# A change to a kernel

A Trainium2 kernel in raw Bass. Each change is traced through the code before it is run; then its result is given, and at the end why.

## The inputs

From the reference program:

~~~python
kernel_name = 'mk_conv_seq_d4_conv_nchw512_r4_7381de'
~~~

The reference program's inputs, by name, type and shape:

~~~text
x: float32 [16, 128, 16, 16]
L0_conv_w1: float32 [16, 256]
L0_conv_b1: float32 [16]
L0_conv_w2: float32 [128, 16]
L0_conv_b2: float32 [128]
L1_conv_reduce_w: float32 [64, 128]
L1_conv_reduce_b: float32 [64]
L1_conv_dw_w: float32 [64, 1, 3, 3]
L1_conv_dw_b: float32 [64]
L1_conv_bn_gamma: float32 [64]
L1_conv_bn_beta: float32 [64]
L1_conv_bn_mean: float32 [64]
L1_conv_bn_var: float32 [64]
L1_conv_gate_w1: float32 [8, 64]
L1_conv_gate_b1: float32 [8]
L1_conv_gate_w2: float32 [64, 8]
L1_conv_gate_b2: float32 [64]
L1_conv_temperature: float32 [8, 1, 1]
L1_conv_post_w: float32 [128, 128]
L1_conv_post_b: float32 [128]
L2_conv_gamma: float32 [128]
L2_conv_beta: float32 [128]
L2_conv_w_qkv: float32 [384, 128]
L2_conv_b_qkv: float32 [384]
L2_conv_w_proj: float32 [128, 128]
L2_conv_b_proj: float32 [128]
L3_conv_Wq: float32 [128, 128, 3, 3]
L3_conv_Wk: float32 [128, 128, 3, 3]
L3_conv_Wv: float32 [128, 128, 3, 3]
L3_conv_Wc: float32 [128, 128, 3, 3]
L3_conv_gamma: float32 [128]
L3_conv_beta: float32 [128]
~~~

## The kernel

This version passes the check below. Parts that the changes do not touch are left out, as marked.

~~~python
from contextlib import ExitStack
import numpy as np
import concourse.bass as bass
from concourse import mybir
N, C, H, W = 16, 128, 16, 16
HW = H * W
PAIRS = N // 2
PX = 2 * HW
P = 128
CH = HW // P
HID0 = 2 * C // 16
MID = C // 2
HID1 = MID // 8
HEADS = 8
DH = C // HEADS
SLOT = 32
QUADS = HEADS * SLOT // P
TAPS = 9
PE_TAPS = 4
PW = W + 2
MIXES = 4
KH = 3
KC = KH * C
WC = MIXES * KC
POS = (2, 0, 1, 3)
HT = W // 2
GC = C // 32
# ... lines 28 to 31 left out
L3_SCALE = float(1.0 / np.sqrt(np.float32(C)))
FAR = -1e30
EARLY = ("sum_x", "energy", "e_min", "att0", "att0_inv", "att0t", "o0", "diff0", "hid0", "z0", "se", "x1", "red",
         "taps0", "taps1", "taps2", "tap0", "tap1", "tap2", "tap3", "tap4", "tapsum")
PE_SLOTS = {"hid1": 3, "z1": 4, "energy": 4, "xht": 5, "dft": 7, "att0t": 7, "o0": 8, "dot1": 9, "even": 11,
            "hid0": 13, "filt": 12, "z0": 14, "patt": 14, "y1": 15, "gsum": 17, "red": 19}
ACT_SLOTS = {"xr": 0, "hid1": 3, "z1": 4, "sum_x": 5, "att0": 6, "att0t": 7, "ab": 7, "o0": 11, "even": 11, "att1": 11,
             "hid0": 13, "filt": 13, "z0": 14, "red": 19, "xn": 20}
DVE_SLOTS = {"n2m": 1, "xh": 3, "xht": 5, "e_min": 5, "att0_inv": 7, "logit1": 9, "att1_n": 12, "gate": 12, "post_att": 14,
             "se": 16, "x2": 16, "x1": 17, "gvar": 17, "xn": 19, "xn_low": 21, "taps0": 20, "taps1": 21, "taps2": 22}
POOL_SLOTS = {"rn": 1, "squares": 8, "diff0": 14, "grstd": 18}
# ... lines 43 to 58 left out
BUSY_AHEAD, BUSY_EVEN, BUSY_PAIR_1 = 13, 2, {s: 3 for s in range(13)}
BUSY_PAIR_0 = {1: 6, 2: 6, 3: 6, 4: 6, **{s: 3 for s in range(5, 16)}, 16: 6, 17: 6, 18: 6, 19: 6}
PE_FIRST = (("energy", 0, 2), ("bias", 0, 3), ("att0t", 0, 3), ("o0", 0, 8), ("hid0", 0, 2), ("z0", 0, 3),
            ("energy", 1, 0), ("red", 0, 4), ("taps", 0, 0), ("att0t", 1, 2), ("o0", 1, 0), ("hid1", 0, 3),
            ("z1", 0, 0), ("hid0", 1, 4), ("xht", 0, 2), ("z0", 1, 0), ("dft", 0, 2), ("dot1", 0, 0),
            ("even", 0, 0), ("red", 1, 0), ("filt", 0, 3), ("patt", 0, 4), ("y1", 0, 0), ("taps", 1, 2),
            ("gsum", 0, 22))
ACT_FIRST = (("sum_x", 0), ("att0", 0), ("att0t", 0), ("o0", 0), ("hid0", 0), ("z0", 0), ("tap_w", 0), ("red", 0), ("att0", 1),
             ("sum_x", 1), ("att0t", 1), ("xr", 0), ("hid1", 0), ("o0", 1), ("z1", 0), ("hid0", 1), ("z0", 1), ("ab", 0), ("red", 1),
             ("even", 0), ("att1", 0), ("filt", 0), ("wqk", 0), ("xn", 0))
DVE_FIRST = (("e_min", 0), ("fixed", 0), ("att0_inv", 0), ("bias", 0), ("se", 0), ("x1", 0), ("e_min", 1), ("taps0", 0), ("taps1", 0), ("att0_inv", 1),
             ("n2m", 0), ("xh", 0), ("xht", 0), ("gate", 0), ("se", 1), ("x1", 1), ("logit1", 0), ("tap0", 1), ("tap1", 1),
             ("att1_n", 0), ("tap2", 1), ("post_att", 0), ("tap3", 1), ("tap4", 1), ("wqk", 0), ("x2", 0), ("gvar", 0), ("tapsum", 1),
# ... lines 72 to 78 stand in the diff
UNITS_END = (2, 3, 3, 3, 7)
LAG = 1
OUT_SLOT = 2 * HEADS + 2
F32 = mybir.dt.float32
F32R = mybir.dt.float32r
ALU = mybir.AluOpType
ACT = mybir.ActivationFunctionType
X = mybir.AxisListType.X
XY = mybir.AxisListType.XY
SMALL = [("ident", P), ("lo_rows", 1), ("hi_rows", 1), ("one_row", 1), ("sign_b", 1),
         ("w1x", HID0), ("w1o", HID0), ("w2", C), ("b1", 1), ("b2", 1),
         ("reduce_w", MID), ("reduce_b", 1), ("dw", TAPS), ("dw_b", 1), ("bn_gamma", 1), ("bn_beta", 1),
         ("bn_mean", 1), ("bn_var", 1), ("gb1", 1), ("gb2", 1), ("bq", QUADS), ("bv", 1), ("bproj", 1),
         ("wproj", C),
         ("gw1", 2 * HID1), ("gw2", P), ("fwd", CH * 2 * P), ("mask1", P), ("mask3", P), ("pixel3", GPX), ("group", P),
         ("mean_all", P), ("inv_aa", HW), ("inv_bb", HW), ("inv_ab", HW), ("even_a", HW), ("even_b", HW),
         ("temp", 1), ("post1", C), ("post2", C), ("post_b", 1), ("combine", 2 * SLOT),
         ("gn_gamma", 1), ("gn_beta", 1), ("wq", QUADS * P), ("wk", QUADS * P),
         ("bk", QUADS), ("wv", C), ("ln_gamma", 1), ("ln_beta", 1)]
# ... lines 98 to 103 left out
def program(nc, x, x_px, small, convs, out):
    with ExitStack() as ctx:
        def sb(name, shape, dt=F32):
            return ctx.enter_context(nc.sbuf_tensor(name, shape, dt))
        def sem(name):
            return ctx.enter_context(nc.semaphore(name))
# ... lines 110 to 113 left out
        w_stage = sb("w_stage", [P, TAPS * C])
        w_hi = sb("w_hi", [P, 3, WC], F32R)
        w_lo = sb("w_lo", [P, 3, WC], F32R)
        neg_b2 = sb("neg_b2", [P, 1])
        neg_gb2 = sb("neg_gb2", [P, 1])
        bn_scale = sb("bn_scale", [P, 1])
        bn_shift = sb("bn_shift", [P, 1])
        bn_tmp = sb("bn_tmp", [P, 2])
        bq_lo = sb("bq_lo", [P, QUADS])
        proj_bias = sb("proj_bias", [P, 1])
        pow_half = sb("pow_half", [P, N])
        ones_r = sb("ones_r", [P, P], F32R)
        x_in = sb("x_in", [P, 2, HW])
# ... lines 127 to 134 stand in the diff
        z0 = sb("z0", [P, 2])
        z0p = sb("z0p", [P, 2])
        se = sb("se", [P, 2])
        x1 = sb("x1", [P, 2, HW])
        red = sb("red", [P, H + 2, PW])
        xr = sb("xr", [P, HW])
        att0_t = sb("att0_t", [P, 2, C])
        sum_xr = sb("sum_xr", [P, 1])
        n2 = sb("n2", [P, 1])
        n2m = sb("n2m", [P, 1])
        rn = sb("rn", [P, 1])
        nrm = sb("nrm", [P, 1])
        xh_ab = sb("xh_ab", [P, 2 * HW])
        xh = xh_ab[:, 0:HW]
        ab = xh_ab[:, HW:2 * HW].rearrange("p (r f) -> p r f", r=2)
        x_t = sb("x_t", [P, 2, CH, C])
        xh_t = sb("xh_t", [P, CH, P])
        att0 = sb("att0", [P, 2, C])
# ... lines 153 to 196 left out
        x2_res = sb("x2_res", [P, 2, HW])
        h_c = sb("h_c", [P, 2, HW])
        x3_pair = sb("x3_pair", [P, 2, HW])
        windows = sb("windows", [P, 2, MIXES, H, HT])
        win_0 = sb("win_0", [P, 2, MIXES, 2, H + 2, HT], F32R)
        win_1 = sb("win_1", [P, 2, MIXES, 2, H + 2, HT], F32R)
        win_hi = [w[:, 0, :, :, :, :] for w in (win_0, win_1)]
        win_lo = [w[:, 1, :, :, :, :] for w in (win_0, win_1)]
        xn_hi, xn_lo = [win_1[:, part, :, 0, 1:H + 1, :].rearrange("p a h t -> p a (h t)") for part in range(2)]
        first = sb("first", [P, 2, HW])
        qkv3 = [sb(n, [P, N * HW]) for n in ("q3", "k3", "v3")]
        c3 = x1[:, :, :].rearrange("p m x -> p (m x)")
        small3 = ab_sq[:, :, :].rearrange("p r f -> p (r f)").rearrange("p (k t) -> p k t", t=HW // GPX)
# ... lines 210 to 219 stand in the diff
        x3_back = qkv3[0]
        act3 = [t[:, :, :].rearrange("p m (h w) -> p m h w", w=W) for t in (x1, x2)]
        windows3 = [t.rearrange("p (a m h t) -> p a m h t", a=MIXES, m=2, t=HT) for t in
                    (prob_flat[:, 0:2 * MIXES * H * HT],
                     nmax2[:, :, :, :, :].rearrange("p s k q c -> p (s k q c)"))]
        y = qkv3[2]
        sum3 = sb("sum3", [P, 2, 2, N])
        tm3 = sb("tm3", [P, N])
        tmv3 = sb("tmv3", [P, 2, N])
        var3 = sb("var3", [P, N])
        rstd3 = sb("rstd3", [P, N])
        la = sb("la", [P, N])
        lma = sb("lma", [P, N])
# ... lines 233 to 236 left out
        ST_BANK = (3, 4)
        O_BANK = 5
        S2_BANK = 6
        CONV = 7
        def h_bank(m):
            return (S2_BANK, S_BANK)[m]
        def s_bank(n):
            if n % 2 == 0:
                return S2_BANK
            return O_BANK if n < HEADS else S_BANK
        def head_of(n):
            return n % HEADS if n < HEADS else n % HEADS ^ 2
        def s_before(n):
            return max([k + 1 for k in range(n) if s_bank(k) == s_bank(n)], default=0)
        cst_loaded, cst2_loaded, x_loaded = sem("cst_loaded"), sem("cst2_loaded"), sem("x_loaded")
        wst_loaded = sem("wst_loaded")
        w_mixed, w_halved, w_split_hi, w_split = sem("w_mixed"), sem("w_halved"), sem("w_split_hi"), sem("w_split")
        pool_set, vec_set, vec_pre, bias_mm = sem("pool_set"), sem("vec_set"), sem("vec_pre"), sem("bias_mm")
        bn_pow, table_loaded = sem("bn_pow"), sem("table_loaded")
        xt_loaded, energy_done, e_min_done = sem("xt_loaded"), sem("energy_done"), sem("e_min_done")
        att0_exp, att0_inv_done, att0t_done, att0t_copied = sem("att0_exp"), sem("att0_inv_done"), sem("att0t_done"), sem("att0t_copied")
        o0_done, o0_scaled, diff0_done, sum_x_done = sem("o0_done"), sem("o0_scaled"), sem("diff0_done"), sem("sum_x_done")
        hid0_done, hid0_relu, z0_done, z0_exp = sem("hid0_done"), sem("hid0_relu"), sem("z0_done"), sem("z0_exp")
        z0_chain, x1_done = sem("z0_chain"), sem("x1_done")
        tap_weights, pe_taps = sem("tap_weights"), sem("pe_taps")
        red_done, red_copied, dw_tap, xr_done, n2_done = sem("red_done"), sem("red_copied"), sem("dw_tap"), sem("xr_done"), sem("n2_done")
        n2m_done, rn_done, xh_done = sem("n2m_done"), sem("rn_done"), sem("xh_done")
        hid1_done, hid1_relu, z1_done, z1_exp, z1_chain = sem("hid1_done"), sem("hid1_relu"), sem("z1_done"), sem("z1_exp"), sem("z1_chain")
        xht_done, xht_copied, dft_done, ab_copied = sem("xht_done"), sem("xht_copied"), sem("dft_done"), sem("ab_copied")
        b_signed_done, squares_done = sem("b_signed_done"), sem("squares_done")
        dot1_done, even_done, filt_done = sem("dot1_done"), sem("even_done"), sem("filt_done")
        logit1_done, nmax1_done, att1_exp, att1_chain = sem("logit1_done"), sem("nmax1_done"), sem("att1_exp"), sem("att1_chain")
# ... lines 269 to 273 left out
        wqk_high, wqk_low, xn_high, xn_low = sem("wqk_high"), sem("wqk_low"), sem("xn_high"), sem("xn_low")
# ... lines 275 to 300 left out
        def conv_bank(j, g):
            if isinstance(j, int) and j == PAIRS - 1 and g % 2:
                return ST_BANK[0]
            if isinstance(j, int) and j == PAIRS - 2 and g in (3, 5):
                return S2_BANK
            if g == 4 and not (isinstance(j, int) and j > PAIRS - 3):
                return ST_BANK[0]
            return CONV
        def is_pair(i, k):
            return isinstance(i, int) and i == k
        def first_block(i):
            return x3_pair if is_pair(i, 1) else x1
        def taps_sum(i):
            return first[:, 0, :] if is_pair(i, 1) else even[:, :]
        def chain_bank(what, i):
            if is_pair(i, 0):
                return bank[{"xht": 3, "dft": 4, "dot1": 3, "even": CONV, "filt": 4, "patt": 3}.get(what, 1)]
# ... lines 318 to 323 stand in the diff
            return [(what, early if what in EARLY else late) for what, at in table.items()
                    if at == s and (early if what in EARLY else late) is not None]
        def conv_steps(kind, j, cj, s):
            if cj is None:
                return []
            if isinstance(j, int) and j == PAIRS - 1:
                now = EVENTS_LAST[kind]
            else:
                now = EVENTS[kind]
            steps = [(cj - 1, EVENTS[kind][s + SLOTS])] if s + SLOTS in EVENTS[kind] and not (isinstance(cj, int) and cj == 0) else []
            return steps + ([(cj, now[s])] if s in now else [])
        def make_windows(dve, src, dst):
            even, odd = src[:, :, :, 0:W:2], src[:, :, :, 1:W:2]
            dve.tensor_scalar(dst[:, 0, :, :, 0:1], odd[:, :, :, 0:1], -1.0, None, ALU.mult)
            dve.tensor_tensor(dst[:, 0, :, :, 1:HT], odd[:, :, :, 0:HT - 1], odd[:, :, :, 1:HT], ALU.subtract)
            half = dve.tensor_tensor(dst[:, 1, :, :, :], even, odd, ALU.add)
            dve.tensor_tensor(dst[:, 2, :, :, :], odd, even, ALU.subtract)
            dve.tensor_copy(dst[:, 3, :, :, HT - 1:HT], even[:, :, :, HT - 1:HT])
            return half, dve.tensor_tensor(dst[:, 3, :, :, 0:HT - 1], even[:, :, :, 0:HT - 1], even[:, :, :, 1:HT],
                                           ALU.subtract)
        def halves(t):
            return t[:, :, :].rearrange("p m (e k) -> p m e k", e=2)
        def after(eng, s, value):
            if not (isinstance(value, int) and value <= 0):
                eng.wait_ge(s, value)
        x_d = x.rearrange("n c h w -> c n (h w)")
        out_d = out.rearrange("n c h w -> c n (h w)")
        block = ctx.enter_context(nc.Block())
        @block.sync
        def _(sp):
            sp.dma_start(x_t[:, :, :, :], x_px[:, 0:2, :, :]).then_inc(xt_loaded, 16)
            sp.dma_start(x_in[:, :, :], x_d[:, 0:2, :]).then_inc(x_loaded, 16)
# ... lines 356 to 364 stand in the diff
                sp.wait_ge(o0_done, i)
                sp.wait_ge(sum_x_done, i)
                sp.wait_ge(diff0_done, i)
                sp.dma_start(x_in[:, :, :], x_d[:, bass.ds(2 * i, 2), :]).then_inc(x_loaded, 16)
            def store_x3(j):
                sp.wait_ge(x3_done, 2 * j + 2)
                sp.dma_start(out_d[:, bass.ds(2 * j, 2), :], x3_pair[:, :, :]).then_inc(x3_kept, 16)
            load_weights(0)
            load_x(1)
            load_x(2)
            load_weights(1)
            load_weights(2)
            load_x(3)
            load_weights(3)
            store_x3(0)
            with sp.Fori(4, PAIRS) as i:
# ... lines 381 to 384 left out
            sp.wait_ge(x3_kept, 16 * PAIRS)
            sp.wait_ge(tot3_done, BATCHES)
            sp.dma_start(x3_back[:, :].rearrange("p (n x) -> p n x", x=HW), out_d).then_inc(x3_back_in, 16)
            with sp.Fori(0, PAIRS) as i:
                sp.wait_ge(y_done, 2 * i + 2)
                sp.dma_start(out_d[:, bass.ds(2 * i, 2), :], y[:, bass.ds(i * PX, PX)]
                             .rearrange("p (m x) -> p m x", m=2)).then_inc(y_stored, 16)
            sp.wait_ge(y_stored, 16 * PAIRS)
        @block.gpsimd
        def _(pool):
            pool.memset(pow_half[:, :], -0.5).then_inc(pool_set, 1)
            pool.memset(red[:, :, :], 0.0).then_inc(pool_set, 1)
            pool.memset(win_0[:, :, :, :, :, :].bitcast(F32), 0.0).then_inc(pool_set, 1)
            pool.memset(nmax2[:, :, :, :, :], 0.0).then_inc(pool_set, 1)
            pool.wait_ge(vec_pre, 1)
            pool.wait_ge(pool_set, 1)
# ... lines 401 to 408 stand in the diff
                pool.tensor_tensor(u2, u1, g[1], ALU.subtract).then_inc(w_mixed, 1)
                pool.wait_ge(w_mixed, 3 * k + 2)
# ... lines 411 to 420 stand in the diff
                if what == "diff0":
                    pool.wait_ge(o0_scaled, 2 * i + 2)
                    pool.wait_ge(x_loaded, 16 * i + 16)
                    pool.tensor_tensor(diff0[:, :, :], x_in[:, :, :], o0[:, :, :], ALU.subtract).then_inc(diff0_done, 1)
                if what == "rn":
                    pool.wait_ge(n2m_done, i + 1)
                    pool.tensor_tensor(rn[:, :], n2m[:, :], pow_half[:, 0:1], ALU.pow).then_inc(rn_done, 1)
                if what == "squares":
                    pool.wait_ge(ab_copied, i + 1)
                    pool.tensor_tensor(b_signed[:, :], ab[:, 1, :], c("sign_b").to_broadcast([P, P]),
                                       ALU.mult).then_inc(b_signed_done, 1)
                    pool.tensor_tensor(ab_sq[:, :, :], ab[:, :, :], ab[:, :, :], ALU.mult).then_inc(squares_done, 1)
                    pool.tensor_tensor(a_times_b[:, :], ab[:, 0, :], ab[:, 1, :], ALU.mult).then_inc(squares_done, 1)
                if what == "grstd":
                    pool.wait_ge(gvar_done, i + 1)
                    pool.tensor_tensor(grstd[:, :], gvar[:, :], pow_half[:, 0:2], ALU.pow).then_inc(grstd_done, 1)
            def residual(i):
                pool.wait_ge(x2_done, 2 * i + 2)
                after(pool, x3_done, 2 * i)
                pool.tensor_tensor(x2_res[:, :, :].rearrange("p m x -> p (m x)"),
                                   x2[:, :, :].rearrange("p m x -> p (m x)"),
                                   proj_bias[:, :].to_broadcast([P, PX]), ALU.add).then_inc(x2_res_done, 1)
            def first_sum(j, w):
                pool.wait_ge(first_copied, 3 * j + w + 1)
                pool.tensor_tensor(first[:, 0, :], first[:, 0, :], first[:, 1, :], ALU.add).then_inc(first_summed, 1)
            def slots(j, late=None, early=None, cj=None):
# ... lines 447 to 457 stand in the diff
                        stage(what, i)
            pool.wait_ge(pool_set, 5)
            pool.memset(v_t[:, :, :, :, DH:DH + 1], 1.0).then_inc(pool_set, 1)
            pool.memset(win_1[:, :, :, :, :, :].bitcast(F32), 0.0).then_inc(pool_set, 1)
# ... lines 462 to 467 stand in the diff
                slots(i - 2, i - 1, i, i - 3)
            slots(PAIRS - 2, PAIRS - 1, None, PAIRS - 3)
            slots(PAIRS - 1, None, None, PAIRS - 2)
            first_sum(PAIRS - 2, 2)
            for w in range(3):
                first_sum(PAIRS - 1, w)
            for b in range(BATCHES):
                pool.wait_ge(att3_normed, b // (BATCHES // 2) + 1)
                if b >= 2:
                    pool.wait_ge(att3t_done, b - 1)
                pool.tensor_tensor(att3_n[b % 2].rearrange("p (t n x) -> p (t n) x", n=N, x=GPX),
                                   c3[:, b * BATCH * N:(b + 1) * BATCH * N].unsqueeze(2).to_broadcast([P, BATCH * N, GPX]),
                                   c("pixel3").unsqueeze(1).to_broadcast([P, BATCH * N, GPX]),
# ... lines 481 to 484 left out
            def low_half(i, s, h):
                pool.wait_ge(last_high, 4 * i + 2 * s + h + 1)
                for m in range(2):
                    ins = pool.tensor_tensor(win_lo[s][:, 2 * h:2 * h + 2, m, 1:H + 1, :],
                                             windows3[s][:, 2 * h:2 * h + 2, m, :, :],
                                             win_hi[s][:, 2 * h:2 * h + 2, m, 1:H + 1, :].bitcast(F32), ALU.subtract)
                ins.then_inc(last_low, 1)
            pool.wait_ge(last_low, 2)
            low_half(0, 1, 0)
            low_half(0, 1, 1)
            with pool.Fori(1, PAIRS // 2) as i:
                for s in range(2):
                    low_half(i, s, 0)
                    low_half(i, s, 1)
        @block.scalar
# ... lines 500 to 511 stand in the diff
                               bank[S_BANK][:, :].rearrange("p (n d) -> p n d", d=DH), ACT.Copy).then_inc(v_copied, 1)
            def ones_rows(i):
                for q in range(QUADS):
                    act.wait_ge(qk_low, 4 * i + QUADS + q + 1)
                    act.activation(k_lo[:, q, :], k_lo[:, q, :].bitcast(F32), ACT.Identity, scale=c("hi_rows"),
                                   bias=c("one_row")).then_inc(k_rows, 1)
            def window_high(j, m):
                k = win_slot(j)
                if k == 0:
                    after(act, group_done, GROUPS * j)
                act.wait_ge(win_done, 2 * j + m + 1)
                act.activation(win_hi[k][:, :, m, 1:H + 1, :], windows[:, m, :, :, :], ACT.Copy).then_inc(win_high, 1)
            def first_copy(j, w):
# ... lines 525 to 527 left out
                act.activation(first[:, :, :].rearrange("p a x -> p (a x)"), bank[conv_bank(j, 2 * w)][:, :],
                               ACT.Copy).then_inc(first_copied, 1)
            def stage(what, i):
                if what == "sum_x":
                    act.wait_ge(x_loaded, 16 * i + 16)
                    for m in range(2):
                        ins = act.activation(x_junk[:, m, :], x_in[:, m, :], ACT.Copy, accum_out=sum_x[:, m:m + 1])
                    ins.then_inc(sum_x_done, 1)
                if what == "att0":
                    act.wait_ge(e_min_done, i + 1)
                    for m in range(2):
                        act.activation(att0[:, m, :], bank[0][:, m * C:(m + 1) * C], ACT.Exp, bias=e_min[:, m:m + 1],
                                       scale=-1.0, accum_out=att0_sum[:, m:m + 1]).then_inc(att0_exp, 1)
                if what == "att0t":
                    act.wait_ge(att0t_done, i + 1)
                    act.activation(att0_t[:, :, :], bank[0][:, 2 * C:4 * C], ACT.Copy).then_inc(att0t_copied, 1)
                if what == "o0":
# ... lines 545 to 547 left out
                    for m in range(2):
                        act.activation(o0[:, m, :], bank[0][:, m * HW:(m + 1) * HW], ACT.Identity,
                                       scale=att0_inv[:, m:m + 1], accum_out=sum_o0[:, m:m + 1]).then_inc(o0_scaled, 1)
                if what == "hid0":
                    act.wait_ge(hid0_done, i + 1)
                    act.activation(hid0[:, :], bank[0][0:HID0, 0:2], ACT.Relu, bias=c("b1", HID0),
                                   scale=1.0 / HW).then_inc(hid0_relu, 1)
                if what == "z0":
                    act.wait_ge(z0_done, i + 1)
                    act.activation(z0[:, :], bank[0][:, 2:4], ACT.Exp, bias=neg_b2[:, :], scale=-1.0).then_inc(z0_exp, 1)
                if what == "red":
                    act.wait_ge(red_done, i + 1)
                    after(act, dw_tap, TAPS * i)
                    act.activation(red[:, 1:H + 1, 1:W + 1], chain_bank(what, i)[:, 0:HW].rearrange("p (h w) -> p h w", w=W),
                                   ACT.Identity, bias=c("reduce_b")).then_inc(red_copied, 1)
                if what == "xr":
                    act.wait_ge(dw_tap, TAPS * i + TAPS)
                    act.activation(xr[:, :], taps_sum(i), ACT.Relu, bias=bn_shift[:, :],
                                   scale=bn_scale[:, :], accum_out=sum_xr[:, :]).then_inc(xr_done, 1)
                    act.wait_ge(xr_done, i + 1)
                    act.activation(sq_junk[:, :], xr[:, :], ACT.Square, accum_out=n2[:, :]).then_inc(n2_done, 1)
                if what == "xn":
                    act.wait_ge(xn_done, 5 * i + 3)
                    for m in range(2):
                        act.activation(xn_hi[:, CH * m:CH * m + CH, :], x2[:, m, :].rearrange("p (k x) -> p k x", k=CH), ACT.Identity, bias=gb[:, m:m + 1],
                                       scale=ga[:, m:m + 1]).then_inc(xn_high, 1)
                if what == "hid1":
                    act.wait_ge(hid1_done, i + 1)
                    act.activation(hid1[:, :], bank[1][0:2 * HID1, HW:HW + 1], ACT.Relu, bias=c("gb1", 2 * HID1),
                                   scale=1.0 / HW).then_inc(hid1_relu, 1)
                if what == "z1":
                    act.wait_ge(z1_done, i + 1)
                    act.activation(z1[:, :], bank[1][:, HW + 1:HW + 2], ACT.Exp, bias=neg_gb2[:, :],
                                   scale=-1.0).then_inc(z1_exp, 1)
                if what == "ab":
                    act.wait_ge(dft_done, i + 1)
                    act.activation(ab[:, :, :], chain_bank("dft", i)[:, HW:HW + 2 * P], ACT.Copy).then_inc(ab_copied, 1)
                if what == "even":
                    act.wait_ge(even_done, i + 1)
                    act.activation(even[:, :], chain_bank(what, i)[:, 0:HW], ACT.Copy).then_inc(even_copied, 1)
# ... lines 588 to 591 left out
                if what == "filt":
                    act.wait_ge(filt_done, i + 1)
                    act.wait_ge(z1_chain, 3 * i + 3)
                    act.activation(filt[:, :], chain_bank(what, i)[:, HW:2 * HW], ACT.Identity, scale=fscale[:, :]).then_inc(filt_scaled, 1)
            def o2_copy(j, g):
                act.wait_ge(pv_done, 2 * QUADS * j + g + 1)
                after(act, ot_done, 2 * j + g // QUADS)
                act.activation(o2[:, g % QUADS, :], bank[O_BANK][:, g % QUADS * HW:(g % QUADS + 1) * HW],
                               ACT.Copy).then_inc(o2_copied, 1)
            def h_copy(j, m):
                act.wait_ge(ht_done, 2 * j + m + 1)
                act.activation(h_c[:, m, :], bank[h_bank(m)][:, 0:HW], ACT.Copy).then_inc(ht_copied, 1)
            def qk_high_parts(i, what):
                for q in range(QUADS):
                    if what == "q":
                        act.wait_ge(qk_done, 4 * i + q + 1)
                        act.activation(q_hm[:, q, :], bank[FRONT[q]][:, :], ACT.Identity, bias=bq_lo[:, q:q + 1],
                                       scale=c("lo_rows")).then_inc(qk_high, 1)
                    else:
                        act.wait_ge(qk_done, 4 * i + QUADS + q + 1)
                        act.activation(k_hi[:, q, :], bank[ST_BANK[q]][:, :], ACT.Identity,
                                       bias=c("bk")[:, q:q + 1]).then_inc(qk_high, 1)
            def slots(j, late=None, early=None, cj=None):
                for s in range(SLOTS):
                    n = s - HEADS
                    before = not (isinstance(j, int) and j == 0)
                    if s == V_SLOT:
                        values(j)
                    if s == HEADS_SLOT and before:
# ... lines 621 to 629 stand in the diff
                        if n % 4 == 0:
                            after(act, pv_done, 2 * QUADS * j + n // 4 - 1)
                        for x in (n, n + 1):
                            act.wait_ge(st_done, 2 * HEADS * j + x + 1)
                            act.activation(prob[:, x // 4 % 2, x % 4, :, :], bank[ST_BANK[x % 2]][:, :], ACT.Exp,
                                           scale=L2_SCALE).then_inc(st_exp, 1)
                    if n > 4 and n % 4 == LAG:
                        o2_copy(j, n // 4 - 1)
                    if s == OUT_SLOT + 1:
                        h_copy(j, 0)
                    if s == OUT_SLOT + 4 and late is None:
                        window_high(j, 0)
                    for what, i in parts(ACT_SLOTS, s, early, late):
# ... lines 643 to 652 left out
            for what, i in ACT_FIRST:
# ... lines 654 to 657 left out
                if what == "tap_w":
                    for t in range(PE_TAPS):
                        act.activation(tap_w[:, t, :], c("ident"), ACT.Copy,
                                       scale=c("dw")[:, TAPS - PE_TAPS + t:TAPS - PE_TAPS + t + 1]).then_inc(tap_weights, 1)
                if what == "wqk":
                    act.wait_ge(cst2_loaded, 16)
                    act.activation(wqk_hi[:, :], wqk, ACT.Copy).then_inc(wqk_high, 1)
# ... lines 665 to 678 left out
            act.activation(ident_r, c("ident"), ACT.Copy).then_inc(mask3_ready, 1)
            act.activation(mask3_r, c("mask3"), ACT.Copy).then_inc(mask3_ready, 1)
            for w in range(3):
                first_copy(PAIRS - 1, w)
            def v3t_copy(b):
                act.wait_ge(v3t_done, b + 1)
                act.activation(v3_t[:, b, :, :], bank[2 + b % 2][:, :], ACT.Copy).then_inc(v3t_copied, 1)
            def exponentials(h):
                act.wait_ge(soft3_chain, 4 * h + 2)
                b = h * BATCHES // 2
                act.activation(compact(b, BATCHES // 2), compact(b, BATCHES // 2), ACT.Exp,
                               scale=L3_SCALE).then_inc(att3_exp, 1)
# ... lines 691 to 694 left out
            for b in range(BATCHES + 1):
                if b < BATCHES:
                    act.wait_ge(att3t_done, b + 1)
                    act.activation(att3_t[:, batch(b)], bank[4 + b % 2][:, :], ACT.Copy).then_inc(att3t_copied, 1)
# ... lines 699 to 701 left out
                if a >= 0:
# ... lines 703 to 705 left out
                    act.activation(virt[:, batch(a)], bank[6 + a % 2][:, :], ACT.Copy).then_inc(virt_copied, 1)
                    act.activation(sq3[a % 2], bank[6 + a % 2][:, :], ACT.Square).then_inc(sq3_done, 1)
            def last_inputs(i, s):
                after(act, last_win, 4 * i + 2 * s - 2)
                if isinstance(i, int) and i == 0:
                    act.wait_ge(ln_ready, s + 1)
                for m in range(2):
                    n = 4 * i + 2 * s + m
                    act.activation(act3[s][:, m, :, :].rearrange("p h (t e) -> p h e t", e=2),
                                   tiled(virt)[:, bass.ds(n, 1), :, :].rearrange("p n (h e) t -> p (n h) e t", e=2),
                                   ACT.Relu, bias=lb[:, bass.ds(n, 1)], scale=la[:, bass.ds(n, 1)]).then_inc(act3_done, 1)
                after(act, last_conv, 2 * i + s - 1)
                for h in range(2):
                    act.wait_ge(last_win, 4 * i + 2 * s + h + 1)
                    for m in range(2):
                        ins = act.activation(win_hi[s][:, 2 * h:2 * h + 2, m, 1:H + 1, :],
                                             windows3[s][:, 2 * h:2 * h + 2, m, :, :], ACT.Copy)
# ... lines 723 to 729 left out
        def _(dve):
            dve.memset(ones_r[:, :].bitcast(F32), 1.0).then_inc(vec_set, 1)
            def fixed():
# ... lines 733 to 737 left out
                dve.tensor_tensor(bn_shift[:, :], c("dw_b"), c("bn_mean"), ALU.subtract).then_inc(vec_pre, 1)
# ... lines 739 to 746 left out
            def stage(what, i):
                if what == "e_min":
                    dve.wait_ge(energy_done, i + 1)
                    dve.tensor_reduce(e_min[:, :], bank[0][:, 0:2 * C].rearrange("p (m c) -> p m c", m=2), X,
# ... lines 751 to 759 left out
                if what == "x1":
# ... lines 761 to 764 left out
                    for m in range(2):
                        dve.scalar_tensor_tensor(first_block(i)[:, m, :], diff0[:, m, :], se[:, m:m + 1], o0[:, m, :],
                                                 ALU.mult, ALU.add).then_inc(x1_done, 1)
                if what in EARLY and what.startswith("tap"):
                    dve.wait_ge(red_copied, i + 1)
                    row = int(what[-1]) if what[:4] == "taps" and what != "tapsum" else None
                    shared = isinstance(i, int) and i < 2
                    dwa = taps_sum(i).rearrange("p (h w) -> p h w", w=W)
                    steps = range(3 * row, min(3 * row + 3, TAPS - PE_TAPS) if shared else 3 * row + 3) if row is not None else \
                        () if what == "tapsum" else (int(what[-1]),)
                    for t in steps:
# ... lines 776 to 779 left out
                        else:
                            dve.wait_ge(dw_tap, TAPS * i + t)
                            dve.scalar_tensor_tensor(dwa, tap, wt, dwa, ALU.mult,
                                                     ALU.add).then_inc(dw_tap, 1)
                    if what == "tapsum" or what == "taps1" and shared:
                        dve.wait_ge(pe_taps, i + 1)
                        dve.wait_ge(dw_tap, TAPS * i + TAPS - PE_TAPS)
# ... lines 787 to 805 left out
                if what == "logit1":
                    if isinstance(i, int) and i == 0:
# ... lines 808 to 818 left out
                if what == "post_att":
                    dve.wait_ge(patt_done, i + 1)
                    dve.wait_ge(xh_done, 2 * i + 2)
                    dve.tensor_scalar(post_att[:, :], chain_bank("patt", i)[:, 0:C], nrm[:, :], None, ALU.mult).then_inc(patt_copied, 1)
# ... lines 823 to 838 left out
                if what == "gvar":
# ... lines 840 to 844 left out
                    dve.scalar_tensor_tensor(gvar[:, :], gmv[:, :, 1], 1e-5, gm2[:, :], ALU.add,
                                             ALU.subtract).then_inc(gvar_done, 1)
# ... lines 847 to 857 left out
                if what == "xn_low":
                    dve.wait_ge(xn_done, 5 * i + 5)
                    dve.wait_ge(xn_high, 2 * i + 2)
                    dve.tensor_tensor(xn_lo, xn[:, :, :].rearrange("p m (k x) -> p (m k) x", k=CH), xn_hi.bitcast(F32),
                                      ALU.subtract).then_inc(xn_low, 1)
            def qk_low_parts(i, what, quads=range(QUADS)):
                for q in quads:
                    if what == "q":
                        dve.wait_ge(qk_high, 4 * i + q + 1)
                        dve.scalar_tensor_tensor(q_hl[:, q, :], bank[FRONT[q]][:, :], c("bq")[:, q:q + 1],
                                                 q_hm[:, q, :].bitcast(F32), ALU.add, ALU.subtract).then_inc(qk_low, 1)
                    else:
                        dve.wait_ge(qk_high, 4 * i + QUADS + q + 1)
                        dve.scalar_tensor_tensor(k_lo[:, q, :], bank[ST_BANK[q]][:, :], c("bk")[:, q:q + 1],
                                                 k_hi[:, q, :].bitcast(F32), ALU.add, ALU.subtract).then_inc(qk_low, 1)
# ... lines 873 to 905 left out
            def window_low(j, m):
                k = win_slot(j)
                dve.wait_ge(win_high, 2 * j + m + 1)
                dve.tensor_tensor(win_lo[k][:, :, m, 1:H + 1, :], windows[:, m, :, :, :],
                                  win_hi[k][:, :, m, 1:H + 1, :].bitcast(F32), ALU.subtract).then_inc(win_low, 1)
            def join(j, w):
                second = bank[conv_bank(j, 2 * w + 1)]
                out = tiled(qkv3[w])[:, bass.ds(2 * j, 2), :, :].rearrange("p n (h e) t -> p n h e t", e=2)
                dve.wait_ge(first_summed, 3 * j + w + 1)
                dve.wait_ge(group_done, GROUPS * j + 2 * w + 2)
                dve.tensor_tensor(first[:, 1, :], first[:, 1, :], second[:, 0:HW], ALU.subtract).then_inc(join_chain, 1)
                for e in range(2):
                    if e:
                        dve.wait_ge(join_chain, 3 * j + w + 1)
                    ins = dve.tensor_tensor(out[:, :, :, e, :], first[:, e, :].rearrange("p (n h t) -> p n h t", n=2, t=HT),
                                            second[:, e * HW:(e + 1) * HW].rearrange("p (n h t) -> p n h t", n=2, t=HT),
                                            (ALU.add, ALU.subtract)[e])
                ins.then_inc(joined, 1)
            def slots(j, late=None, early=None, cj=None):
                before = not (isinstance(j, int) and j == 0)
                for s in range(SLOTS):
# ... lines 927 to 934 left out
                    if s in WINDOW_SLOTS and before:
                        make_window(j - 1, WINDOW_SLOTS.index(s))
                    if s == ADD_SLOT and before:
                        add_x2(j - 1, 1)
                    if s in LOW_SLOTS and before:
                        window_low(j - 1, LOW_SLOTS.index(s))
# ... lines 941 to 952 left out
            for what, i in DVE_FIRST:
# ... lines 954 to 958 left out
                if what == "wqk":
                    dve.wait_ge(wqk_high, 1)
                    dve.tensor_tensor(wqk_lo[:, :], wqk, wqk_hi[:, :].bitcast(F32), ALU.subtract).then_inc(wqk_low, 1)
# ... lines 962 to 980 left out
            def shift3(h):
# ... lines 982 to 986 left out
                dve.tensor_tensor(part, part, max3[:, cols].unsqueeze(2).to_broadcast([P, BATCHES // 2 * BATCH, N]),
                                  ALU.subtract).then_inc(soft3_chain, 1)
# ... lines 989 to 997 left out
            def sums(b):
                if b >= 2:
                    dve.wait_ge(tot3_done, b - 1)
                for k, (source, ready) in enumerate(((virt[:, batch(b)], virt_copied), (sq3[b % 2], sq3_done))):
# ... lines 1002 to 1023 left out
            dve.scalar_tensor_tensor(var3[:, :], tmv3[:, 1, :], 1e-5, tm3[:, :], ALU.add, ALU.subtract).then_inc(var3_done, 1)
# ... lines 1025 to 1037 left out
            def first_low(h):
                dve.wait_ge(last_high, h + 1)
                for m in range(2):
                    ins = dve.tensor_tensor(win_lo[0][:, 2 * h:2 * h + 2, m, 1:H + 1, :],
                                            windows3[0][:, 2 * h:2 * h + 2, m, :, :],
                                            win_hi[0][:, 2 * h:2 * h + 2, m, 1:H + 1, :].bitcast(F32), ALU.subtract)
                ins.then_inc(last_low, 1)
            def last_join(i, s):
# ... lines 1046 to 1058 left out
                dve.tensor_tensor(odd, odd, m2, ALU.subtract).then_inc(last_chain, 1)
# ... lines 1060 to 1062 left out
                dve.tensor_tensor(odd, odd, m3, ALU.subtract).then_inc(y_done, 1)
# ... lines 1064 to 1077 left out
        def _(pe):
            mm, tr = pe.matmul, pe.transpose
            ident = c("ident")
            def product(w, slot, dst, g, k):
                hi, lo = conv_weights(w)
                mix, row = 2 * (g % 2) + k // KH, k % KH
                o = POS[mix] * KC + row * C
                hi, lo = hi[:, o:o + C], lo[:, o:o + C]
                x_hi, x_lo = [t[slot][:, mix, :, row:row + H, :] for t in (win_hi, win_lo)]
                dst = dst[:, k // KH * HW:(k // KH + 1) * HW]
                mm(dst, hi, x_hi, start=(row == 0), stop=False)
                mm(dst, hi, x_lo, start=False, stop=False)
                return mm(dst, lo, x_hi, start=False, stop=(row == KH - 1))
            def first_mix(w, slot, dst, j):
                hi, lo = conv_weights(w)
                o = POS[0] * KC
                for row in range(KH):
                    x_hi = win_hi[slot][:, 0, :, row:row + H, :]
                    mm(dst[:, 0:HW], hi[:, o + row * C:o + row * C + C], x_hi, start=(row == 0), stop=False)
                    mm(dst[:, 0:HW], lo[:, o + row * C:o + row * C + C], x_hi, start=False, stop=False)
                pe.wait_ge(win_low, 2 * j + 2)
                for row in range(KH):
                    mm(dst[:, 0:HW], hi[:, o + row * C:o + row * C + C], win_lo[slot][:, 0, :, row:row + H, :],
# ... lines 1101 to 1105 left out
            def stage(what, i):
                if what == "energy":
# ... lines 1108 to 1110 left out
                    for m in range(2):
                        for q in range(CH):
                            ins = mm(bank[0][:, m * C:(m + 1) * C], x_t[:, m, q, :], x_t[:, m, q, :],
                                     start=(q == 0), stop=(q == CH - 1))
                    ins.then_inc(energy_done, 1)
                if what == "att0t":
                    pe.wait_ge(att0_exp, 2 * i + 2)
                    for m in range(2):
                        ins = tr(bank[0][:, (2 + m) * C:(3 + m) * C], att0[:, m, :], ident)
                    ins.then_inc(att0t_done, 1)
                if what == "o0":
# ... lines 1122 to 1141 left out
                if what == "hid1":
                    if isinstance(i, int) and i == 0:
# ... lines 1144 to 1182 left out
                if what == "patt":
# ... lines 1184 to 1186 left out
                    mm(chain_bank(what, i)[:, 0:C], att1_n[:, :], c("post1"), start=True, stop=True).then_inc(patt_done, 1)
                if what == "y1":
# ... lines 1189 to 1192 left out
                    pe.wait_ge(z0_exp, i + 1 if isinstance(i, int) and i == PAIRS - 1 else i + 2)
# ... lines 1194 to 1202 left out
            def project(i, what, quads=range(QUADS), early=None):
                x_hi, x_lo = xn_hi, xn_lo
                if what == "q":
                    if isinstance(i, int) and i == 0:
# ... lines 1207 to 1211 left out
                if what in "qk":
                    w_at = "qk".index(what) * QUADS * P
# ... lines 1214 to 1222 left out
                    if what == "q":
                        pe.wait_ge(xn_low, i + 1)
                        for q in quads:
                            mm(dst[q], wqk_hi[:, q * P:(q + 1) * P], x_lo, start=False, stop=True).then_inc(qk_done, 1)
                if what == "v":
                    after(pe, h_scaled, 2 * i)
                    for m in range(2):
                        for k in range(CH):
                            o = (m * CH + k) * C
                            ins = mm(bank[S_BANK][:, o:o + C], xn[:, m, k * P:(k + 1) * P], c("wv"), start=True, stop=True)
# ... lines 1233 to 1321 left out
            def heads_t(j, m):
                pe.wait_ge(h_scaled, 2 * j + m + 1)
                if m and not (isinstance(j, int) and j == PAIRS - 1):
# ... lines 1325 to 1331 left out
            def convolve(j, u0, u1):
                last_pair = isinstance(j, int) and j == PAIRS - 1
                for u in range(u0, u1):
# ... lines 1335 to 1339 left out
                    if k == 0 and g % 2 == 0 and isinstance(j, int) and j == 0:
                        pe.wait_ge(w_split, g // 2 + 1)
# ... lines 1342 to 1364 left out
            def slots(j, late=None, early=None, cj=None):
                before = not (isinstance(j, int) and j == 0)
                now = CONV_LAST if late is None else CONV_NOW
                units = sum(now)
                left = cj is not None and not (isinstance(cj, int) and cj == 0)
# ... lines 1370 to 1422 left out
            def taps(i):
                pe.wait_ge(tap_weights, PE_TAPS)
                pe.wait_ge(red_copied, i + 1)
                after(pe, dw_tap, TAPS * i)
                for k in range(PE_TAPS):
                    t = TAPS - PE_TAPS + k
# ... lines 1429 to 1444 left out
            pe.wait_ge(w_split, 3)
# ... lines 1446 to 1453 left out
            q3, k3, v3 = qkv3
# ... lines 1455 to 1466 left out
            def v3_transposed(b):
# ... lines 1468 to 1471 left out
                for g in range(BATCH):
                    ins = tr(bank[2 + b % 2][:, g * C:(g + 1) * C], v3[:, tile(b, g)], ident)
# ... lines 1474 to 1511 left out
            pe.wait_ge(w_split, 4)
# ... lines 1513 to 1524 left out
def constants():
# ... lines 1526 to 1531 left out
    t["mean_all"] = np.full((P, P), 1.0 / (C * HW))
# ... lines 1533 to 1558 left out
_OUT = ((N, C, H, W), "float32")
def kernel(**inputs):
# ... lines 1561 to 1576 left out
    t["w1x"], t["w1o"] = a["L0_conv_w1"].T[:C], a["L0_conv_w1"].T[C:]
# ... lines 1578 to 1580 left out
    t["dw"] = twice(a["L1_conv_dw_w"].reshape(MID, TAPS))
# ... lines 1582 to 1599 left out
    convs = _np.concatenate([a["L3_conv_W" + k].transpose(1, 3, 2, 0).reshape(C, TAPS * C) for k in "qkvc"], 1)
    x_px = a["x"].reshape(N, C, CH, P).transpose(3, 0, 2, 1)
    arrays = {"x": _np.ascontiguousarray(a["x"]), "x_px": _np.ascontiguousarray(x_px), "small": small, "convs": _np.ascontiguousarray(convs)}
# ... lines 1603 to 1606 left out
    program(nc, ap["x"], ap["x_px"], ap["small"], ap["convs"], out)
    r = _run(nc, [arrays], core_ids=[0])
    return r.results[0]["out"]
~~~

## The check

Each version is built for the chip and then run in the instruction-level simulator with its race detector on. The run must end, and the outputs must be finite and agree with the reference within bounds. A version can fail by a data race, a semaphore race, a deadlock, NaN or inf, wrong values, a read of memory that it has not written, or a refusal by the build. The simulator fills memory that was never written with NaN and refuses most reads of bytes that still belong to an earlier tile.

## Change 1, to the kernel above

~~~diff
--- before.py
+++ after.py
@@ -72,7 +72,7 @@
              ("xn", 0), ("xn_low", 0))
 POOL_FIRST = (("diff0", 0), ("rn", 0), ("diff0", 1), ("squares", 0), ("grstd", 0))
 BUSY_NORM = 34
-MIX_SLOTS, SPLIT_SLOTS, WLOW_SLOTS = ((2, 13), (2, 10)), ((9, 16), (6, 15)), ((10, 19), (7, 17))
+MIX_AT, SPLIT_AT, WLOW_AT = {(0, 0): 0, (0, 9): 1, (1, 2): 2, (7, 5): 3}, {(0, 4): 0, (1, 4): 1, (1, 7): 2, (7, 7): 3}, {(0, 6): 0, (1, 5): 1, (1, 9): 2, (7, 13): 3}
 K_LOW_SLOT, V_SLOT, HEADS_SLOT, PROJECT_SLOT, ONES_SLOT = 1, 2, 4, 5, 5
 WINDOW_SLOTS, ADD_SLOT, RESIDUAL_SLOT, HIGH_SLOTS, LOW_SLOTS = (3, 11), 6, 7, (8, 12), (11, 12)
 LN_GROUPS = (slice(0, 2), slice(2, N))
@@ -127,8 +127,8 @@
         e_min = sb("e_min", [P, 2])
         att0_sum = sb("att0_sum", [P, 2])
         att0_inv = sb("att0_inv", [P, 2])
-        o0 = sb("o0", [P, 2, HW])
-        diff0 = sb("diff0", [P, 2, HW])
+        first_pair = sb("first_pair", [P, 2, 2, HW])
+        o0, diff0 = first_pair[:, 0, :, :], first_pair[:, 1, :, :]
         sum_o0 = sb("sum_o0", [P, 2])
         sum_x = sb("sum_x", [P, 2])
         hid0 = sb("hid0", [HID0, 2])
@@ -210,10 +210,12 @@
         max3, att3_sum, att3_inv = small3[:, 0, :], small3[:, 1, :], small3[:, 2, :]
         ident_r, mask3_r = q_max[:, 0, 0:P], q_max[:, 0, P:2 * P]
         att3_n = [x_in[:, :, :].rearrange("p m x -> p (m x)"), xn[:, :, :].rearrange("p m x -> p (m x)")]
-        sq3 = [o0[:, :, :].rearrange("p m x -> p (m x)"), diff0[:, :, :].rearrange("p m x -> p (m x)")]
+        sq3 = [t.rearrange("p m x -> p (m x)") for t in (o0, diff0)]
         v3_t = prob_flat.rearrange("p (b g c) -> p b g c", g=BATCH, c=C)
         w3_hi, w3_lo = sb("w3_hi", [P, WC], F32R), sb("w3_lo", [P, WC], F32R)
-        w_mix = qkv3[2][:, 0:2 * KC]
+        w_second = qkv3[1][:, 0:TAPS * C]
+        w_mix_early = [qkv3[2][:, 0:2 * KC], qkv3[1][:, TAPS * C:TAPS * C + 2 * KC], qkv3[2][:, 0:2 * KC]]
+        w_mix_late = first_pair[:, :, :, :].rearrange("p a m x -> p (a m x)")[:, 0:2 * KC]
         tap_w = qkv3[0][:, 0:PE_TAPS * P].rearrange("p (t c) -> p t c", t=PE_TAPS)
         att3_t = qkv3[0]
         virt = qkv3[1]
@@ -318,6 +320,10 @@
             return bank[S2_BANK if what == "red" and is_pair(i, 1) else 1]
         def conv_weights(w):
             return (w_hi[:, w, :], w_lo[:, w, :]) if w < 3 else (w3_hi, w3_lo)
+        def stage_of(w):
+            return w_second if w == 1 else w_stage[:, :]
+        def mix_scratch(w):
+            return w_mix_early[w] if w < 3 else w_mix_late
         def win_slot(j):
             return 1 if isinstance(j, int) and j == PAIRS - 1 else 0
         def parts(table, s, early, late):
@@ -356,9 +362,9 @@
             sp.dma_start(cst[:, 0:FIRST_W], small[:, 0:FIRST_W]).then_inc(cst_loaded, 16)
             sp.dma_start(cst[:, FIRST_W:], small[:, FIRST_W:]).then_inc(cst2_loaded, 16)
             def load_weights(k):
-                if k:
-                    sp.wait_ge(w_split, k)
-                sp.dma_start(w_stage[:, :], convs[:, k * 3 * KC:(k + 1) * 3 * KC]).then_inc(wst_loaded, 16)
+                if k > 1:
+                    sp.wait_ge(w_split, 1 if k == 2 else k)
+                sp.dma_start(stage_of(k), convs[:, k * 3 * KC:(k + 1) * 3 * KC]).then_inc(wst_loaded, 16)
             def load_x(i):
                 sp.wait_ge(energy_done, i)
                 sp.dma_start(x_t[:, :, :, :], x_px[:, bass.ds(2 * i, 2), :, :]).then_inc(xt_loaded, 16)
@@ -401,8 +407,8 @@
             pool.tensor_tensor(bn_tmp[:, 1:2], bn_tmp[:, 0:1], pow_half[:, 0:1], ALU.pow).then_inc(bn_pow, 1)
             pool.memset(v_t[:, :, :, :, :], 0.0).then_inc(pool_set, 1)
             def mix_weights(k):
-                g = [w_stage[:, x * KC:(x + 1) * KC] for x in range(3)]
-                u1, u2 = w_mix[:, 0:KC], w_mix[:, KC:2 * KC]
+                g = [stage_of(k)[:, x * KC:(x + 1) * KC] for x in range(3)]
+                u1, u2 = mix_scratch(k)[:, 0:KC], mix_scratch(k)[:, KC:2 * KC]
                 pool.wait_ge(wst_loaded, 16 * (k + 1))
                 pool.tensor_tensor(u1, g[0], g[2], ALU.add).then_inc(w_mixed, 1)
                 pool.wait_ge(w_mixed, 3 * k + 1)
@@ -411,10 +417,10 @@
                 pool.tensor_tensor(u1, u1, g[1], ALU.add).then_inc(w_mixed, 1)
             def weights_low(k, hi, lo):
                 pool.wait_ge(w_split_hi, 2 * k + 2)
-                pool.tensor_tensor(lo[:, 0:2 * KC], w_mix, hi[:, 0:2 * KC].bitcast(F32), ALU.subtract)
+                pool.tensor_tensor(lo[:, 0:2 * KC], mix_scratch(k), hi[:, 0:2 * KC].bitcast(F32), ALU.subtract)
                 for x in range(2):
                     o = (2 + x) * KC
-                    ins = pool.tensor_tensor(lo[:, o:o + KC], w_stage[:, 2 * x * KC:(2 * x + 1) * KC],
+                    ins = pool.tensor_tensor(lo[:, o:o + KC], stage_of(k)[:, 2 * x * KC:(2 * x + 1) * KC],
                                              hi[:, o:o + KC].bitcast(F32), ALU.subtract)
                 ins.then_inc(w_split, 1)
             def stage(what, i):
@@ -447,11 +453,10 @@
                 for s in range(SLOTS):
                     if s == RESIDUAL_SLOT:
                         residual(j)
-                    if isinstance(j, int) and j < 2 and s in WLOW_SLOTS[j]:
-                        k = 2 * j + WLOW_SLOTS[j].index(s)
-                        weights_low(k, *conv_weights(k))
-                    if isinstance(j, int) and j < 2 and s in MIX_SLOTS[j]:
-                        mix_weights(2 * j + MIX_SLOTS[j].index(s))
+                    if isinstance(j, int) and (j, s) in WLOW_AT:
+                        weights_low(WLOW_AT[j, s], *conv_weights(WLOW_AT[j, s]))
+                    if isinstance(j, int) and (j, s) in MIX_AT:
+                        mix_weights(MIX_AT[j, s])
                     for k, w in conv_steps(1, j, cj, s):
                         first_sum(k, w)
                     for what, i in parts(POOL_SLOTS, s, early, late):
@@ -462,6 +467,7 @@
             for what, i in POOL_FIRST:
                 stage(what, i)
             pool.wait_ge(vec_set, 6)
+            pool.wait_ge(xn_low, 1)
             slots(0, 1, 2)
             slots(1, 2, 3, 0)
             with pool.Fori(4, PAIRS) as i:
@@ -500,12 +506,12 @@
         def _(act):
             def split_weights(k, hi):
                 act.wait_ge(w_mixed, 3 * k + 3)
-                act.activation(w_mix, w_mix, ACT.Copy, scale=0.5).then_inc(w_halved, 1)
+                act.activation(mix_scratch(k), mix_scratch(k), ACT.Copy, scale=0.5).then_inc(w_halved, 1)
                 act.activation(hi[:, 2 * KC:].rearrange("p (x c) -> p x c", x=2),
-                               w_stage[:, :].rearrange("p (x c) -> p x c", x=3)[:, 0:3:2, :],
+                               stage_of(k).rearrange("p (x c) -> p x c", x=3)[:, 0:3:2, :],
                                ACT.Copy).then_inc(w_split_hi, 1)
                 act.wait_ge(w_halved, k + 1)
-                act.activation(hi[:, 0:2 * KC], w_mix, ACT.Copy).then_inc(w_split_hi, 1)
+                act.activation(hi[:, 0:2 * KC], mix_scratch(k), ACT.Copy).then_inc(w_split_hi, 1)
             def values(i):
                 act.wait_ge(v_done, i + 1)
                 act.activation(v_t[:, :, :, :, :].rearrange("p m k h w -> p (m k h) w")[:, :, 0:DH],
@@ -621,9 +627,8 @@
                         h_copy(j - 1, 1)
                     if s == ONES_SLOT:
                         ones_rows(j)
-                    if isinstance(j, int) and j < 2 and s in SPLIT_SLOTS[j]:
-                        k = 2 * j + SPLIT_SLOTS[j].index(s)
-                        split_weights(k, conv_weights(k)[0])
+                    if isinstance(j, int) and (j, s) in SPLIT_AT:
+                        split_weights(SPLIT_AT[j, s], conv_weights(SPLIT_AT[j, s])[0])
                     if s in HIGH_SLOTS and before:
                         window_high(j - 1, HIGH_SLOTS.index(s))
                     if n >= 0 and n % 2 == 0:
~~~

### Trace

1. Hunks in order.
   - Slot tables become `MIX_AT`, `SPLIT_AT`, `WLOW_AT`, keyed by (pair, slot).
   - `o0` and `diff0` become halves of `first_pair` ([P,2,2,256]).
   - `sq3` is rebuilt from those views.
   - `w_second` is `qkv3[1]` columns 0:1152. The scratch for k=1 is `qkv3[1]` 1152:1920, for k=0 and 2 it is `qkv3[2]` 0:768, and for k=3 it is `first_pair` 0:768.
   - `stage_of` and `mix_scratch` select them.
   - `load_weights`: k=1 loses its wait, k=2 waits `w_split` 1, k=3 waits 3. All still increment `wst_loaded`.
   - Pool `mix_weights`, `weights_low` and ACT `split_weights` use the selectors.
   - Pool gains `pool.wait_ge(xn_low, 1)` before `slots(0, 1, 2)`.

2. Shapes. KC = 384, 2·KC = 768, TAPS·C = 1152, and 1152+768 = 1920 is within the 4096 columns of a `qkv3` tensor. `first_pair` flattens to 1024 columns, so 0:768 covers all of `o0` and `diff0[:,0,:]`. `stage_of(k).rearrange("p (x c) -> p x c", x=3)` divides 1152 by 3. All the changed operands are fp32 SBUF, legal for Pool and ACT. The footprint of `first_pair` equals the two old tensors.

3. Does the new Pool wait form a cycle? `xn_low` 1 comes from DVE_FIRST's ("xn_low", 0). Pool work for pair 0 on that path is `diff0`, `rn`, `squares`, `grstd`, all in POOL_FIRST before the wait. `diff0` 1 is there too, for ("x1", 1) in DVE_FIRST. Nothing printed in DVE_FIRST needs Pool's slots. Closed.

4. Slot order by hand. k=0: Pool mixes at (0,0), ACT splits at (0,4) after `w_mixed` 3, Pool's low at (0,6) waits `w_split_hi` 2. k=1: mix (0,9), split (1,4) after `w_mixed` 6, low (1,5) after `w_split_hi` 4. k=2: mix (1,2), split (1,7), low (1,9). k=3: mix (7,5), split (7,7), low (7,13). Each engine meets k in increasing order, so the counts 3k+3, 2k+2 and k+1 fit. Mix 2 precedes low 1 on Pool: its scratch is `qkv3[2]` and its stage is `w_stage`, while k=1 lives in `qkv3[1]`, so no clash. PE's first use of weight 1 waits `w_split` 2. The slot in which PE reaches it depends on CONV_NOW, in left-out lines, so no cycle can be claimed.

5. Is `qkv3[1]` overwritten by a join too early? `join(0, 1)` waits `group_done` 4. That group follows PE's `pe.wait_ge(w_split, g // 2 + 1)` with g=2, hence `w_split` 2, raised after low 1's last read. The same argument with `w_split` 3 covers `qkv3[2]` and `join(0, 2)`. Closed.

6. Is `first_pair` free when mix 3 writes it at (7,5)? The last readers are DVE's `x1` for pair 7, which runs as early work at j=5, slot 17. The `x2_done` wait of `residual(6)` is not sufficient evidence, since `x2` for pair 6 is at slot 16. Pool's `rn` for pair 7, at j=6 slot 1, waits `n2m_done` 8. That value needs `n2` of pair 7, hence `xr`, the taps and `red` of pair 7, which are computed from its `x1`. So the reads are complete. Later, ACT's write `sq3` follows `att3t_done`, which needs Pool's `att3_n`, behind low 3 on Pool's strict FIFO. Closed.

7. Is `w_stage` reused safely? Load 2 waits `w_split` 1: low 0 reads `w_stage` last, and it waited `w_split_hi` 2, so ACT's reads are complete. Load 3 waits `w_split` 3, after low 2. Load 1 writes `w_second`, which no printed line used earlier. The bytes are protected against overwriting.

8. Are they protected against being read before they land? The reader is `pool.wait_ge(wst_loaded, 16 * (k + 1))`: thresholds 16, 32, 48, 64. Formerly load 1 was issued after `w_split` 1, which implied load 0 had been awaited. Now SP runs:
   - load 0;
   - `load_x(1)`;
   - `load_x(2)`, with waits on `energy_done`, `o0_done`, `sum_x_done`, `diff0_done`;
   - load 1, with no further wait.

   The printed producers of those semaphores read x and constants. None awaits `wst_loaded`, whose only printed wait is in `mix_weights`, on Pool after POOL_FIRST. So nothing printed makes load 1 wait on `wst_loaded`.

9. The next pair. Load 2 waits `w_split` 1, raised at Pool (0,6). Pool waits `wst_loaded` 32 only at (0,9), so nothing shows load 1 finished when load 2 is issued. With load 0 complete (16), the remaining 16 up to 32 can come from loads 1 and 2 mixed. Mix 1 could read `w_second` half filled, possibly before any write to those bytes. In contrast load 3 waits `w_split` 3, and low 2 follows mix 2's wait for 48: ordered.

10. Does the shared SP queue restore the order? The Trainium skill's page on DMA says completion is not FIFO per issuing engine. It also says that two DMAs in flight on one semaphore can satisfy a threshold before the earlier has landed, and advises one semaphore per in-flight slot. Issue order therefore does not close the suspicion.

11. Do other semaphores of the kernel already rely on this? `load_x` waits `energy_done` i and `sum_x_done` i, both raised after the previous load was awaited. `cst_loaded` and `cst2_loaded` are separate. `y_stored` is awaited only at its full total, 16·PAIRS. None excuses an intermediate threshold with two loads in flight.

12. Weighing. Aliases and counts close. The open fault is `wst_loaded`: wait 32 can be met by increments of different unordered DMAs. In time load 1 probably lands long before load 2, so values may come out right, but an order-based detector would object at the first such wait. If the detector takes one queue's DMAs as ordered, the version passes. The forecast is a semaphore race on `wst_loaded`.

Verdict before the run: it fails with a semaphore race (chance of passing: 34 in 100).

### Result

The version failed with a semaphore race.

~~~text
SemaphoreRace: Pool (I-198) waits for semaphore $103 wst_loaded >= 32, which can be met by SP (I-69) (incremented it to 32) and also by SP (I-71) (incremented it to 48): on hardware the wait may pass after either.
~~~

## Trying a fix

Step 9 found this: Pool I-198 is mix 1's wait for `wst_loaded` 32, SP I-69 is load 1 and SP I-71 is load 2. Load 1 needs its own semaphore, with the other thresholds renumbered.

~~~diff
--- before.py
+++ after.py
@@ -252,5 +252,5 @@
             return max([k + 1 for k in range(n) if s_bank(k) == s_bank(n)], default=0)
         cst_loaded, cst2_loaded, x_loaded = sem("cst_loaded"), sem("cst2_loaded"), sem("x_loaded")
-        wst_loaded = sem("wst_loaded")
+        wst_loaded, w_second_loaded = sem("wst_loaded"), sem("w_second_loaded")
         w_mixed, w_halved, w_split_hi, w_split = sem("w_mixed"), sem("w_halved"), sem("w_split_hi"), sem("w_split")
         pool_set, vec_set, vec_pre, bias_mm = sem("pool_set"), sem("vec_set"), sem("vec_pre"), sem("bias_mm")
@@ -365,5 +365,6 @@
                 if k > 1:
                     sp.wait_ge(w_split, 1 if k == 2 else k)
-                sp.dma_start(stage_of(k), convs[:, k * 3 * KC:(k + 1) * 3 * KC]).then_inc(wst_loaded, 16)
+                loaded = w_second_loaded if k == 1 else wst_loaded
+                sp.dma_start(stage_of(k), convs[:, k * 3 * KC:(k + 1) * 3 * KC]).then_inc(loaded, 16)
             def load_x(i):
                 sp.wait_ge(energy_done, i)
@@ -410,5 +411,5 @@
                 g = [stage_of(k)[:, x * KC:(x + 1) * KC] for x in range(3)]
                 u1, u2 = mix_scratch(k)[:, 0:KC], mix_scratch(k)[:, KC:2 * KC]
-                pool.wait_ge(wst_loaded, 16 * (k + 1))
+                pool.wait_ge(w_second_loaded if k == 1 else wst_loaded, 16 * max(k, 1))
                 pool.tensor_tensor(u1, g[0], g[2], ALU.add).then_inc(w_mixed, 1)
                 pool.wait_ge(w_mixed, 3 * k + 1)
~~~

Load 1 alone raises `w_second_loaded` to 16. Loads 0, 2 and 3 raise `wst_loaded` to 16, 32 and 48; load 2 follows `w_split` 1 and load 3 follows `w_split` 3, so each follows the preceding wait. No wait is added. The patch costs one semaphore, whose room is likely but not fully printed. A hidden race on `first_pair` or a late slot remains the main risk. Chance of passing: 85 in 100.

The patched version passed the check.

The run confirms that the patched version passes the check; it was not run on a chip. The patch cures the fault by giving each threshold one possible source. It adds no order between the loads, keeps load 1's early issue and costs one semaphore. The message names only 32.

## Why change 1 failed

A `wait_ge` for a count is safe from a further increment if that increment is ordered after the wait or after the increments that the wait counted. The message shows a case where neither holds. The Trainium skill's DMA page gives the hardware ground: engines finish independently, so loads in flight on one semaphore can fill a threshold together. Before the change, load 2 waited for `w_split` 2, which follows mix 1. A chip could thus let mix 1 read `w_second` partly filled; the real timing was not run.

The trace in hindsight. The forecast before the run of change 1 was right. Step 9 decided it.

Wait 16 is not reported by the message. The patched version separates loads 0 and 1 too. The result settles step 12's doubt about one queue: being issued by SP in order did not excuse loads 1 and 2. Step 4 left PE's slot to left-out lines, and step 3's no-cycle finding rested on printed lines only; the patched version ran to its end, so neither hid a deadlock.

To carry over. When a DMA's issue wait is relaxed so that loads overlap, check for each intermediate threshold on their shared semaphore that the next load's increments are ordered after that threshold's wait, or after the increments that the wait counts. Otherwise restore such an order or give the overlapping load its own semaphore.
